# A change to a kernel

A Trainium2 kernel in raw Bass. Each change is traced through the code before it is run; then its result is given, and at the end why.

## The inputs

From the reference program:

~~~python
kernel_name = 'mk_gnn_resnorm_d4_gnn_r16_0c8bf1'
~~~

The reference program's inputs, by name, type and shape:

~~~text
x: float32 [6250, 256]
src: int32 [106250]
dst: int32 [106250]
edge_weight: float32 [106250]
L0_gnn_weight: float32 [256, 256]
L0_gnn_attn_l: float32 [4, 64]
L0_gnn_attn_r: float32 [4, 64]
L1_gnn_W: float32 [256, 256]
L2_gnn_W1: float32 [256, 256]
L2_gnn_b1: float32 [256]
L2_gnn_W2: float32 [256, 256]
L2_gnn_b2: float32 [256]
L3_gnn_W: float32 [256, 256]
~~~

## The kernel

This version passes the check below. Parts that the changes do not touch are left out, as marked.

~~~python
from contextlib import ExitStack
import concourse.bass as bass
from concourse import mybir
F32 = mybir.dt.float32
F32R = mybir.dt.float32r
BF16 = mybir.dt.bfloat16
I32 = mybir.dt.int32
U32 = mybir.dt.uint32
ALU = mybir.AluOpType
ACT = mybir.ActivationFunctionType
AX = mybir.AxisListType
N, D, E = 6250, 256, 106250
P = 128
NBK = 49
LAST = N - (NBK - 1) * P
EC = 831
ETAIL = E - (P - 1) * EC
NC = 18
# ... lines 19 to 21 left out
NPR = 25
NPOS = NPR + 1
# ... lines 24 to 26 left out
NDW = max(ND.values())
NBW = NBK - NDW
PITCH = 17
CB, NB = 2, 4
NBT = (NPOS + CB - 1) // CB
AHEAD, LEAD, SLACK = 6, 28, 24
EPS = 1e-5
NG, NM, NX = 7, 4, 4
# ... lines 35 to 38 left out
DB = 7
NDEG = (EC + 7) // 8
ROW_AT, WINDOW_AT, TURN_AT = 3, 8, (14, 15, 16)
DIGIT_AT = (22, 23, 24, 25, 26, 27, 28)
DEGREE_AT, ROOT_AT = 37, 44
# ... lines 44 to 50 stand in the diff
NHEAD = 2 * len(HEAD)
class Lane:
    def __init__(self, e):
        self.e, self.past = e, {}
    def wait_ge(self, sem, value):
        if value > self.past.get(sem, 0):
            self.past[sem] = value
            self.e.wait_ge(sem, value)
# ... lines 59 to 64 left out
def follow_first(groups, blocks_before):
    V_, S_, T_ = [], [], []
# ... lines 67 to 108 left out
def follow_late():
    V_, S_, T_ = [], [], []
# ... lines 111 to 166 left out
    done = [(NC * (b + 1), b) for b in range(chunks_of(p) // NC)]
    for i in range(NBK - chunks_of(p) // NC):
        done.append((min(k for k in range(chunks_of(p) + 1) if dense_of(p, k) >= NBK * (i + 1)), NB0[p] + i))
# ... lines 170 to 172 left out
def follow_pass(p):
    V_, S_, T_ = [], [], []
    for k, b in complete(p):
# ... lines 176 to 184 left out
        else:
# ... lines 186 to 189 left out
            S_.append((k, ("root", b)))
# ... lines 191 to 194 left out
            S_.append((k, ("normalize", b)))
            k += 1
        T_ += [(k, ("turn", b)), (k + 2, ("multiply", b))]
        S_ += [(k + 1, ("turned", b)), (k + 3, ("table", b))]
    return by_due(V_), by_due(S_), by_due(T_)
# ... lines 200 to 204 left out
def last_place(b, pair):
    return max(j for j in range(NPOS) if pair_at(b, j) == pair)
def build_order():
    dense = {(2 * d + 1) * NBK // (2 * NDW): NBW + d for d in range(NDW)}
    others = iter(range(NBW))
    return [dense[i] if i in dense else next(others) for i in range(NBK)]
BORDER = build_order()
def build_steps():
    V_, S_, T_ = [], [], []
# ... lines 214 to 222 stand in the diff
            T_.append((k + c * 14 // NC, ("permute", i, c)))
        S_.append((k + 15, ("cells", i)))
        k += 18
        for j in range(NPOS):
            at_ = k + j * PITCH // NPOS
            if j % CB == 0:
                V_.append((at_, ("pairhot", i, j // CB)))
                if b >= NBW:
                    S_.append((at_ + 1, ("third", i, j // CB)))
            T_.append((at_ + 1, ("pair", i, j)))
            pair = pair_at(b, j)
            whole = j == last_place(b, pair) and (pair % 2 == 1 or pair == NPR - 1)
            if whole:
                S_.append((at_ + 2, ("keep", i, pair // 2)))
            if b >= NBW:
                T_.append((at_ + 2, ("weigh", i, j)))
                if whole:
                    S_.append((at_ + 3, ("keepw", i, pair // 2)))
    V_.append((PITCH * NBK + NC, ("bad",)))
    return by_due(V_), by_due(S_), by_due(T_)
BUILD = build_steps()
def head_steps():
    V_, S_, T_ = [], [], []
# ... lines 246 to 260 left out
        for d, step in BUILD[engine]:
            out[d].append(step)
    if p == 3:
        for k, step in HEAD_STEPS[engine]:
# ... lines 265 to 283 left out
def general(nc, ctx, a, out, XS, TAB, settled):
    sb = lambda n, s, d=F32: ctx.enter_context(nc.sbuf_tensor(n, s, d))
# ... lines 286 to 303 left out
    GP = [ctx.enter_context(nc.psum_tensor(f"GP{i}", [P, 512], F32)) for i in range(8)]
# ... lines 305 to 309 left out
    pe0, n_ = {}, 2
# ... lines 311 to 315 left out
    at = {}
    part = lambda j: GP[j // 2][:, (j % 2) * D:(j % 2 + 1) * D]
    scale = {1: gd[0], 2: gd[1], 3: gd[1], 4: gd[2]}
    def vector(e):
        n = [0]
        def done(ins, name=None):
            ins.then_inc(s_gv, 1)
            n[0] += 1
            if name is not None:
                at[name] = n[0]
# ... lines 326 to 347 left out
        def sums(item, key, idx, weighted, take):
            for g, blocks in enumerate(groups):
                step(e.tensor_scalar, gkg[:, :], key[:, :], float(-g * GB * P), None, ALU.add, name=(item, g))
                base, p0 = n[0], pe0[item] + g * (EC + 1) + 1
                with e.Fori(0, EC) as i:
# ... lines 353 to 356 left out
                    e.wait_ge(s_gv, i * 4 + (base + 3))
                    if weighted:
                        e.tensor_scalar(gM[:, :], giota[:, :], gkc[:, 0:1], gR[:, 1:2], ALU.is_equal, ALU.mult).then_inc(s_gv, 1)
                    else:
                        e.tensor_scalar(gM[:, :], giota[:, :], gkc[:, 0:1], None, ALU.is_equal).then_inc(s_gv, 1)
# ... lines 362 to 430 left out
    def tensor(e):
# ... lines 432 to 441 left out
        def sums(item, rows, width):
            for g, blocks in enumerate(groups):
                base = at[item, g]
                e.wait_ge(s_gv, base)
                for i in range(7):
                    ins = e.matmul(GP[i][:, :], gz[:, 0:P], gz[:, :], start=True, stop=True)
                ins.then_inc(s_gp, 1)
                with e.Fori(0, EC) as i:
                    e.wait_ge(s_gv, i * 4 + (base + 4))
                    if item[0] == "sum":
                        e.wait_ge(s_gg[item[1]], i * 16 + 16 * (g * EC + 1))
                    for j in range(len(blocks)):
                        ins = e.matmul(part(j)[:, 0:width], gM[:, j * P:(j + 1) * P], rows[:, 0:width], start=False, stop=True,
                                       skip_group_check=True)
                    ins.then_inc(s_gp, 1)
# ... lines 457 to 472 left out
    def gpsimd(e):
        e.wait_ge(s_gv, at["begin"])
        e.iota(giota[:, :], [[1, GB * P]], base=0, channel_multiplier=0, allow_small_or_imprecise_dtypes=True).then_inc(s_gi, 1)
        e.iota(gpid[:, :], [[1, 1]], base=0, channel_multiplier=1, allow_small_or_imprecise_dtypes=True).then_inc(s_gi, 1)
        e.memset(gone[:, :], 1.0).then_inc(s_gq, 1)
        for q in (1, 2, 3, 4):
            e.wait_ge(s_gs, 16 * NBK * q)
            e.wait_ge(s_gz, 16 * 4)
            for g in range(len(groups)):
                base = at[("sum", q), g]
                with e.Fori(0, EC) as i:
                    e.wait_ge(s_gv, i * 4 + (base + 3))
# ... lines 485 to 492 left out
        for t_, n_ in ((gki[0], "dst"), (gki[1], "src"), (gw, "edge_weight")):
# ... lines 494 to 497 left out
        for t_, n_ in zip(gW, ("L1_gnn_W", "L2_gnn_W1", "L2_gnn_W2", "L3_gnn_W")):
            dma(t_[:, :, :], a[n_].rearrange("(t p) d -> p t d", p=P), s_gd)
        for t_, n_ in zip(gb, ("L2_gnn_b1", "L2_gnn_b2")):
# ... lines 501 to 512 left out
def program(nc, a, out):
# ... lines 514 to 519 left out
    with ExitStack() as ctx:
        flag = ctx.enter_context(nc.sbuf_tensor("flag", [1, 1], I32))
        named = {}
        def sem(n):
            if n not in named:
                named[n] = ctx.enter_context(nc.semaphore(n))
            return named[n]
# ... lines 527 to 529 left out
        sb = tiles(whole)
        X = sb("X", [P, NBK, D])
# ... lines 532 to 535 left out
        d1, d2, d3 = (sb(f"d{i}", [P, NBK]) for i in range(3))
        rstd = rq[4]
        bank = [whole.enter_context(nc.psum_tensor(f"PS{i}", [P, 512], F32)) for i in range(8)]
        PA, PT, PH, PR, PC = bank[0:2], bank[2], bank[3], bank[4], bank[5]
        PB = [bank[6], bank[7]]
        half = lambda t_, i: t_[:, (i % 2) * D:(i % 2 + 1) * D]
# ... lines 542 to 544 left out
        sb = tiles(last)
        HH = sb("HH", [P, 2, NBK, D], F32R)
# ... lines 547 to 550 left out
        sb = tiles(passes)
        H = sb("H", [P, NBK, D])
        rows4 = ExitStack()
        sb = tiles(rows4)
# ... lines 555 to 557 left out
        sb = tiles(early)
        win = sb("win", [P, 3, HC * P], I32)
        fst, rowi = sb("fst", [P, 2], I32), sb("rowi", [P, 1], U32)
        fstf, row98, o98, part, thr = (sb(n_, [P, 1]) for n_ in ("fstf", "row98", "o98", "part", "thr"))
        irep16 = sb("irep16", [P, 16, 6], BF16)
        dhb = [sb(f"dhb{i}", [P, 3 * DB, 16, 6], BF16) for i in range(2)]
# ... lines 564 to 569 stand in the diff
        dsum = sb("dsum", [P, NBK, 8])
        W1 = sb("Wt0", [P, 2, D])
        al, alb = sb("al", [P, NBK, 4]), sb("alb", [P, NBK, 4])
        amx, asum = sb("amx", [P, NBK]), sb("asum", [P, NBK])
        srcN, dstN = sb("srcN", [P, NBK], U32), sb("dstN", [P, NBK], U32)
        cnt = sb("cnt", [P, 2 * NBK])
        off98, pi = sb("off98", [P, 1]), [sb(f"pi{i}", [P, 1], I32) for i in range(3)]
        st98, sti = sb("st98", [P, 1]), sb("sti", [P, 1], U32)
        degI, dkI = sb("degI", [P, NBK]), sb("dkI", [P, NBK])
        keyi = sb("keyi", [P, EC], I32)
        early.close()
        late = ExitStack()
        sb = tiles(late)
        keyS = sb("keyS", [P, EC], I32)
        tS = [sb(f"tS{i}", [P, EC], I32) for i in range(2)]
        hi, lof = sb("hi", [P, EC], BF16), sb("lof", [P, EC], BF16)
        irep2, irep49 = sb("irep2", [P, P, 2], BF16), sb("irep49", [P, NBK, 8], BF16)
# ... lines 587 to 597 stand in the diff
        atp = [sb(f"atp{i}", [P, 512], BF16) for i in range(4)]
        wdoh = [sb(f"wdoh{i}", [P, 3, P, CB], BF16) for i in range(NB)]
        awp = [sb(f"awp{i}", [P, 512]) for i in range(3)]
        atf = [sb(f"atf{i}", [P, 512]) for i in range(2)]
        fill = sb("fill", [P, FILL_B])
        pay2 = sb("pay2", [P, NBK, 2, NC], BF16)
        pieces = ExitStack()
        sb = tiles(pieces)
        aw = [sb(f"aw{i}", [P, 7, P]) for i in range(NAW)]
        pieces.close()
        sb = tiles(passes)
        slots = sb("slots", [P, NBK, NC])
        clb = [sb(f"clb{i}", [P, 5, NPOS], BF16) for i in range(2)]
        clf = [sb(f"clf{i}", [P, NPOS]) for i in range(2)]
        clw = [sb(f"clw{i}", [P, NPOS]) for i in range(2)]
        payw = sb("payw", [P, NDW, 3, NC], BF16)
# ... lines 614 to 619 stand in the diff
        onehots = ExitStack()
        M = [tiles(onehots)(f"M{i}", [P, P]) for i in range(NM)]
        onehots.close()
        Mr = [sb(f"Mr{i}", [P, P], F32R) for i in range(NM)]
# ... lines 624 to 636 left out
        R = [sb(f"R{i}", [P, 2 * D], F32R) for i in range(NR - 1)]
        turned2 = ExitStack()
        xT += [tiles(turned2)(f"xT{i}", [P, 2, P]) for i in range(NX // 2, NX)]
        turned2.close()
        R.append(sb(f"R{NR - 1}", [P, 2 * D], F32R))
        tot, bad, ok = sb("tot", [P, 1]), sb("bad", [P, 1]), sb("ok", [P, 2])
        rt = [sb(f"rt{i}", [P, NBK]) for i in range(4)]
# ... lines 644 to 649 stand in the diff
        KW = win[0:2 * NBK, 2, :].bitcast(F32)
        s_v = sem("s_v")
        at = {}
        s_io, s_tr, s_xt, s_pj, s_ev = sem("s_io"), sem("s_tr"), sem("s_xt"), sem("s_pj"), sem("s_ev")
        s_mm, s_nt, s_st, s_wn, s_tot = sem("s_mm"), sem("s_nt"), sem("s_st"), sem("s_wn"), sem("s_tot")
# ... lines 655 to 660 stand in the diff
        s_el, s_e4 = [sem(f"s_el{i}") for i in range(4)], sem("s_e4")
        s_la = [sem(f"s_la{i}") for i in range(NAW)]
        s_t3, s_h3 = [sem(f"s_t3{i}") for i in range(2)], [sem(f"s_h3{i}") for i in range(8)]
        s_dgs, s_sq3, s_bad, s_w4, s_wt = sem("s_dgs"), sem("s_sq3"), sem("s_bad"), sem("s_w4"), sem("s_wt")
        s_cv, s_ca, s_p4, s_ld = sem("s_cv"), sem("s_ca"), sem("s_p4"), [sem(f"s_ld{i}") for i in range(3)]
        s_tb = [None] + [sem(f"s_tb{i}") for i in range(1, 4)]
        s_g = [sem(f"s_g{i}") for i in range(NG)]
        s_xs, s_out = sem("s_xs"), sem("s_out")
        L = {n: sem(f"l_{n}") for n in ("w0", "dst0", "dst1", "row", "atl", "atr", "sN", "sNt", "dN", "dNt", "src", "win",
                                        "W1", "W2", "W3", "W4", "b1", "b2")}
        l_x = [sem(f"l_x{i}") for i in range(9)]
# ... lines 672 to 716 left out
        def built(w):
# ... lines 718 to 723 left out
            w.wait_ge(s_pc, NPOS * NBK)
            w.wait_ge(s_wg, NPOS * NDW)
# ... lines 726 to 746 left out
        SET = [[PR, PC, PB[0], PB[1]], [PA[0], PA[1], PT, PH]]
        def vector(e):
            w = Lane(e)
            n = [0]
            def done(ins, name=None):
                ins.then_inc(s_v, 1)
                n[0] += 1
                if name is not None:
                    at[name] = n[0]
                return n[0]
            def after(*names):
                for name in names:
                    w.wait_ge(s_v, at[name])
# ... lines 760 to 774 left out
            w.wait_ge(s_io, 2)
# ... lines 776 to 785 left out
            done(e.tensor_copy(srcN[:, :], PA[0][:, 64:64 + NBK]), "srcN")
            done(e.tensor_scalar(off98[:, :], pid[:, :], float(NBK) - 0.5, float(HC * P), ALU.is_ge, ALU.mult), "off98")
            w.wait_ge(s_io, 4)
# ... lines 789 to 796 left out
            done(e.scalar_tensor_tensor(out=thr[:, :], in0=pid[:, :], scalar=float(P), in1=thr[:, :], op0=ALU.mult, op1=ALU.add), "thr")
# ... lines 798 to 806 left out
            for t in range(2):
                for col, vec in ((256, atr), (260, atl)):
# ... lines 809 to 811 left out
                    done(e.tensor_reduce(W0[:, t, col:col + 4], heads(wtmp[:, :]), AX.X, ALU.add), "wa")
# ... lines 813 to 816 left out
            done(e.tensor_scalar(pi[2][:, :], pi[1][:, :], 8, None, ALU.logical_shift_right), "pi2")
# ... lines 818 to 821 left out
            for i in range(8):
                if i:
                    w.wait_ge(s_v, n[0])
                    done(e.tensor_scalar(rt[0][:, i:i + 1], rt[0][:, i - 1:i], 16.0, None, ALU.add))
                w.wait_ge(s_v, n[0])
# ... lines 827 to 832 stand in the diff
            after("keyf", "thr")
            done(e.tensor_scalar(junk[0:98, :], keyf[0:98, :], thr[0:98, 0:1], 0.0, ALU.is_lt, ALU.add, accum_out=part[0:98, :]), "part")
            after("part")
            done(e.tensor_scalar(st98[0:98, :], part[0:98, :], o98[0:98, 0:1], float(E - SPAN), ALU.add, ALU.min), "st98")
            after("st98", "off98")
            done(e.tensor_tensor(sti[0:98, :], st98[0:98, :], off98[0:98, :], ALU.add), "sti")
            def soft(g, i):
# ... lines 840 to 842 left out
                bc = lambda t_: t_[:, s7].unsqueeze(2).to_broadcast([P, n7, 4])
# ... lines 844 to 848 left out
                elif i == 1:
                    done(e.tensor_reduce(amx[:, s7], A_, AX.X, ALU.max), ("soft", g, 1))
                elif i == 2:
                    done(e.tensor_tensor(B_, A_, bc(amx), ALU.subtract), ("soft", g, 2))
                elif i == 3:
                    w.wait_ge(s_ex, g + 1)
                    done(e.tensor_reduce(asum[:, s7], A_, AX.X, ALU.add), ("soft", g, 3))
# ... lines 856 to 933 left out
            done(e.scalar_tensor_tensor(out=flat(cell), in0=vm, scalar=-64.0, in1=t0, op0=ALU.mult, op1=ALU.add), "cell")
# ... lines 935 to 938 left out
            done(e.tensor_scalar(pay2[:, :, 1, :], dlo[:, :, :], 1.0, None, ALU.add), "pay1")
# ... lines 940 to 990 left out
            done(e.tensor_tensor(d1[:, :], d1[:, :], dkI[:, :], ALU.mult), "d1")
# ... lines 992 to 1057 left out
            def onehot(p, k):
# ... lines 1059 to 1061 left out
                if p == 1:
                    ins = e.tensor_scalar(M[m % NM][:, :], iot[:, :], dlo[:, b, c:c + 1], None, ALU.is_equal)
                else:
                    ins = e.tensor_scalar(Mr[m % NM][:, :], iot[:, :], dlo[:, b, c:c + 1], None, ALU.is_equal)
                done(ins, ("M", m))
                if p > 1:
                    slot, _ = gather_of(pass_gather(p, k))
                    both = R[m % NR]
                    w.wait_ge(s_rw, m - NK + 1)
                    done(e.scalar_tensor_tensor(out=both[:, D:2 * D], in0=G[slot][:, 0:D], scalar=wD[:, b, c:c + 1],
                                                in1=both[:, 0:D].bitcast(F32), op0=ALU.mult, op1=ALU.subtract), ("low", m))
            def degrees(i):
# ... lines 1074 to 1076 left out
                w.wait_ge(s_dgs, i - 1)
                for q in range(0, g, 2):
                    g2 = min(2, g - q)
                    done(e.tensor_tensor(column_pair(B, q)[:, :, 0:g2], irep2[:, :, 0:g2],
# ... lines 1081 to 1086 stand in the diff
                if kind == "low":
                    low(i)
                    return
                b = BORDER[i] if kind not in ("deg", "dinv") else i
                own, j = b // 2, i % 2
                if kind == "pieces":
                    done(e.tensor_copy(payw[:, :, 0, :], wD[:, NBW:NBK, :]), "piece0")
                    after("piece0")
                    done(e.tensor_tensor(wrest[:, :, :], wD[:, NBW:NBK, :], payw[:, :, 0, :], ALU.subtract), "rest0")
                    after("rest0")
                    done(e.tensor_copy(payw[:, :, 1, :], wrest[:, :, :]), "piece1")
                    after("piece1")
                    done(e.tensor_tensor(wrest[:, :, :], wrest[:, :, :], payw[:, :, 1, :], ALU.subtract), "rest1")
                    after("rest1")
                    done(e.tensor_copy(payw[:, :, 2, :], wrest[:, :, :]), "piece2")
# ... lines 1102 to 1149 stand in the diff
                    w.wait_ge(s_pm, NC * (i - 1) + c + 1)
                    done(e.tensor_scalar(S[:, c, :], iob[:, 0:P], slots[:, b, c:c + 1], None, ALU.is_equal), ("place", i, c))
                elif kind == "pairhot":
                    n_ = NBT * i + step[2]
                    j0 = CB * step[2]
                    g = min(CB, NPOS - j0)
                    value = lambda q, m_: clb[j][:, q, j0:j0 + g].unsqueeze(1).to_broadcast([P, m_, g])
                    w.wait_ge(s_ce, i + 1)
                    if n_ >= NB:
                        before = n_ - NB
                        w.wait_ge(s_pc, batch_end(before))
                        if BORDER[before // NBT] >= NBW:
                            w.wait_ge(s_wg, batch_end(before) - NPOS * (before // NBT - weighed_before(before // NBT)))
                    done(e.tensor_tensor(doh[n_ % NB][:, :, 0:g], irepD[:, :, 0:g], value(1, P), ALU.is_equal), ("doh", n_))
                    for q in range(g):
                        done(e.tensor_scalar(soh[n_ % NB][:, q, :], iob[:, :], clf[j][:, j0 + q:j0 + q + 1], None, ALU.is_equal),
                             ("pairhot", n_))
                    if b >= NBW:
                        after(("doh", n_))
                        done(e.tensor_tensor(wdoh[n_ % NB][:, 0:2, :, 0:g], doh[n_ % NB][:, :, 0:g].unsqueeze(1).to_broadcast([P, 2, P, g]),
                                             clb[j][:, 2:4, j0:j0 + g].unsqueeze(2).to_broadcast([P, 2, P, g]), ALU.mult), ("weighted", n_))
                elif kind == "bad":
                    after(("place", NBK - 1, NC - 1))
                    done(e.tensor_scalar(slots[:, :, :], slots[:, :, :], 127.5, 0.0, ALU.is_ge, ALU.add, accum_out=bad[:, :]), "bad")
# ... lines 1174 to 1186 left out
                elif kind == "deg":
                    if b == 0:
                        w.wait_ge(s_io, 9)
# ... lines 1190 to 1207 left out
            def low(q):
                b = HEAD_BLOCKS[q]
                w.wait_ge(s_hi, q + 1)
                e.tensor_tensor(HH[:, 1, b, :], H4[:, b, :], HH[:, 0, b, :].bitcast(F32), ALU.subtract).then_inc(s_lo, 1)
# ... lines 1212 to 1272 left out
        def scalar(e):
# ... lines 1274 to 1283 left out
            def turned(i):
# ... lines 1285 to 1287 left out
                e.copy(xT_of(i)[:, :, :].rearrange("p t n -> p (t n)"), turns(i)[:, 0:D]).then_inc(s_xt, 1)
            def rows(b):
                w.wait_ge(s_pj, b + 1)
                e.copy(H[:, b, :], PB[b % 2][:, 0:D])
                e.copy(alb[:, b, :], PB[b % 2][:, D:D + 4]).then_inc(s_ev, 1)
            def table(p, b):
                i = PLACE[p - 1][b]
                w.wait_ge(s_pj, project_at(p, i) + 1)
                if p == 1:
                    w.wait_ge(s_v, max(at["d1"], at["mix", b]))
# ... lines 1298 to 1310 left out
            def normalize(p, b, name):
                w.wait_ge(s_v, at["nmr", p, name])
                e.activation(X[:, b, :], X[:, b, :], ACT.Identity, bias=nmr[:, b:b + 1], scale=rstd[:, b, 0:1]).then_inc(s_nm, 1)
# ... lines 1314 to 1359 left out
            e.copy(W4[:, 0, 0:D], PT[:, 0:D])
            e.copy(W4[:, 1, 0:D], PA[1][:, 0:D]).then_inc(s_w4, 1)
            def weight_column(k):
# ... lines 1363 to 1365 left out
                e.copy(G[slot][:, D:D + 1], wD[:, k // NC, k % NC:k % NC + 1]).then_inc(s_wc, 1)
            def weighted_rows(p, k):
# ... lines 1368 to 1373 left out
                e.activation(R[m % NR][:, 0:D], G[slot][:, 0:D], ACT.Copy, scale=wD[:, k // NC, k % NC:k % NC + 1]).then_inc(s_rw, 1)
            def high(q):
                b = HEAD_BLOCKS[q]
                w.wait_ge(s_dn, DN0[4])
                w.wait_ge(s_v, at["own", 3, b])
                w.wait_ge(s_ev, project_of(4, b) + 1)
                e.copy(HH[:, 0, b, :], H4[:, b, :]).then_inc(s_hi, 1)
# ... lines 1381 to 1386 stand in the diff
                    w.wait_ge(s_pm, NC * (i + 1))
                    if i >= 2:
                        n_ = NBT * (i - 1) - 1
                        w.wait_ge(s_v, max(at["pairhot", n_], at.get(("weighted", n_), 0)))
                    e.copy(clf[i % 2][:, :], PC[:, 0:NPOS])
                    if q_ == 5:
                        e.copy(clw[i % 2][:, :], PC[:, 4 * NPOS:5 * NPOS])
                    e.copy(clb[i % 2][:, 0:q_, :].rearrange("p k t -> p (k t)"), PC[:, 0:q_ * NPOS]).then_inc(s_ce, 1)
                elif step[0] == "third":
# ... lines 1396 to 1399 left out
                    for q in range(min(CB, NPOS - j0)):
                        ins = e.activation(wdoh[n_ % NB][:, 2, :, q], doh[n_ % NB][:, :, q], ACT.Copy, scale=clw[i % 2][:, j0 + q:j0 + q + 1])
                    ins.then_inc(s_tw, 1)
                elif step[0] == "keep":
                    i, m_ = step[1], step[2]
                    n_ = i * (NSG - 1) + m_ - 1
                    wid = 512 if m_ < NSG - 1 else D
                    w.wait_ge(s_pc, i * NPOS + last_place(BORDER[i], min(2 * m_ + 1, NPR - 1)) + 1)
                    if m_ == 0:
                        w.wait_ge(s_af[i % 2], 16 * (i // 2))
                        e.copy(atf[i % 2][:, :], fill_bank(*step)[:, :]).then_inc(s_ar, 1)
                    else:
                        w.wait_ge(s_ap[n_ % 4], 16 * (n_ // 4))
                        e.copy(atp[n_ % 4][:, 0:wid], fill_bank(*step)[:, 0:wid]).then_inc(s_ar, 1)
                elif step[0] == "keepw":
                    i, m_ = step[1], step[2]
                    n_ = weighed_before(i) * NSG + m_
                    wid = 512 if m_ < NSG - 1 else D
                    w.wait_ge(s_wg, weighed_before(i) * NPOS + last_place(BORDER[i], min(2 * m_ + 1, NPR - 1)) + 1)
                    w.wait_ge(s_wp[n_ % 3], 16 * (n_ // 3))
                    e.copy(awp[n_ % 3][:, 0:wid], fill_bank(*step)[:, 0:wid]).then_inc(s_kw, 1)
# ... lines 1421 to 1449 left out
            def cast(j):
# ... lines 1451 to 1453 left out
                e.copy(cr[(j + 1) % 2][:, :, 0:wide(g)], br[j % 3][:, :, 0:wide(g)]).then_inc(s_ca, 1)
# ... lines 1455 to 1473 left out
        def tensor(e):
# ... lines 1475 to 1504 left out
            def windows(q):
# ... lines 1506 to 1511 left out
                for i, c in enumerate(range(5) if q % 2 == 0 else range(5, HC)):
                    ins = e.transpose((PH, PR)[q % 2][:, i * 98:(i + 1) * 98], src_[:, c * P:(c + 1) * P], ident[0:98, 0:98])
                ins.then_inc(s_wn, 1)
            def digits(r):
# ... lines 1516 to 1518 left out
                for b in range(DB):
                    for i in range(3):
                        q = 3 * b + i
                        ins = e.matmul((PC, PR)[r % 2][0:96, b * 48:(b + 1) * 48], dhb[r % 2][:, q, :, :].rearrange("p t i -> p (t i)"),
                                       dha[r % 2][:, q, :, :].rearrange("p t i -> p (t i)"), start=i == 0, stop=i == 2)
                ins.then_inc(s_dg, 1)
# ... lines 1525 to 1529 left out
            for b in range(NBK):
# ... lines 1531 to 1536 left out
                if b == DEGREE_AT:
                    w.wait_ge(s_v, max(at["dsum"], at["pick8"], at["mask6"]))
                    for i in range(8):
                        ins = e.matmul(PC[:, 0:NBK], pick8[0:96, i, :], dsum[0:96, :, i], start=i == 0, stop=i == 7)
                    ins.then_inc(s_ds, 1)
                    w.wait_ge(s_v, at["tot"])
                    e.matmul(PR[:, 0:1], ones[:, :], tot[:, :], start=True, stop=True).then_inc(s_tot, 1)
# ... lines 1544 to 1551 left out
            def follow(p, step):
                kind, b = step
                if kind == "turn":
# ... lines 1555 to 1558 left out
                    turn(turn_of(p + 1, b), hb[PLACE[2][b] % 3] if p == 2 else X[:, b, :])
# ... lines 1560 to 1569 left out
            for i in range(2):
                for j in range(2):
                    ins = e.transpose((PT, PA[1])[i][:, j * P:(j + 1) * P], W4r[:, j, i * P:(i + 1) * P], ident[:, :])
            ins.then_inc(s_wt, 1)
            def behind_(step):
# ... lines 1575 to 1577 left out
                    degrees(i)
                    return
                if kind == "head":
                    head(i)
# ... lines 1582 to 1606 stand in the diff
                    ps = half(fill_bank("keep", i, pair // 2), pair)
                    w.wait_ge(s_v, at["pairhot", n_])
                    fill_free(w, "keep", i, pair // 2)
                    d_, s_ = doh[n_ % NB][:, :, q], soh[n_ % NB][:, q, :]
                    if j == own:
                        e.matmul(ps, d_, s_, start=True, stop=False)
                        ins = e.matmul(ps[:, (b % 2) * P:(b % 2 + 1) * P], identb[:, :], identb[:, :], start=False, stop=False)
                    else:
                        ins = e.matmul(ps, d_, s_, start=j != own + 1, stop=True)
                    ins.then_inc(s_pc, 1)
                elif kind == "weigh":
# ... lines 1618 to 1623 left out
                    for h in range(2):
                        for t in range(3):
                            ins = e.matmul(ps[:, h * P:(h + 1) * P], soh[n_ % NB][:, q, h * P:(h + 1) * P], wdoh[n_ % NB][:, t, :, q],
                                           start=j != own + 1 and h == 0 and t == 0, stop=t == 2, skip_group_check=True)
                    ins.then_inc(s_wg, 1)
                elif kind == "bad":
                    w.wait_ge(s_v, at["bad"])
                    w.wait_ge(s_ce, NBK)
                    e.matmul(PC[:, 0:1], ones[:, :], bad[:, :], start=True, stop=True).then_inc(s_bad, 1)
            def degrees(n_):
# ... lines 1634 to 1639 left out
                for i in range(g):
                    ins = e.matmul(PR[:, 0:NBK], column_pair(B, i)[:, :, i % 2], oh[:, :, i], start=c0 + i == 0, stop=c0 + i == EC - 1)
                ins.then_inc(s_dgs, 1)
            def unit(p, u):
# ... lines 1644 to 1657 left out
                ins = e.matmul(ps, aw[n_ % NAW][:, s_ % 7, :], H[:, s_, :], start=s_ == 0, stop=s_ == NBK - 1)
                if s_ % 7 == 6:
                    ins.then_inc(s_dn, 1)
            def head(n):
                i, part = HEAD[n // 2], HEAD_PARTS[n % 2]
# ... lines 1663 to 1666 left out
                w.wait_ge(s_lo, n // 2 * PB_ + part[-1] + 1)
                for bb in part:
                    for s in range(4):
                        ins = e.matmul(SET[0][s][:, :], cr[counts][:, bb, s * P:(s + 1) * P], HH[:, :, i * PB_ + bb, :],
                                       start=n == 0 and bb == 0, stop=n == NHEAD - 1 and bb == PB_ - 1)
                ins.then_inc(s_e4, 1)
            def aggregate(p):
                other = behind(p, 2)
                end = chunks_of(p)
                for k in range(end):
# ... lines 1677 to 1696 left out
                    else:
                        e.matmul(ps, Mr[m % NM][:, :], R[m % NR][:, :], start=c == 0, stop=c == NC - 1).then_inc(s_mm, 1)
# ... lines 1699 to 1714 left out
            def piece(j):
# ... lines 1716 to 1719 left out
                for bb in range(PB_):
                    b = i * PB_ + bb
                    for s in blocks_of(g):
                        ins = e.matmul(SET[g % 2][s % 4][:, :], cr[(j + 1) % 2][:, bb, (s % 4) * P:(s % 4 + 1) * P], HH[:, :, b, :],
                                       start=b == 0, stop=b == NBK - 1)
                ins.then_inc(s_p4, 1)
# ... lines 1726 to 1735 left out
        def gpsimd(e):
            w = Lane(e)
            io = lambda t_, pat, base=0, cm=0: e.iota(t_, pat, base=base, channel_multiplier=cm,
                                                      allow_small_or_imprecise_dtypes=True).then_inc(s_io, 1)
            io(iot[:, :], [[1, P]])
# ... lines 1741 to 1746 stand in the diff
                if i >= NG:
                    slot_free(w, i)
                ids = (dstN, srcN)[i % 2]
                e.indirect_dma_start(G[slot][:, 0:D], None, a["x"],
                                     bass.IndirectOffsetOnAxis(ap=ids[:, i // 2:i // 2 + 1], axis=0)).then_inc(s_g[slot], 16)
            for b in range(NBK):
# ... lines 1753 to 1756 left out
                if b == WINDOW_AT:
                    w.wait_ge(s_v, at["sti"])
                    for t_, n_ in ((KD, "dst"), (KS, "src"), (KW, "edge_weight")):
                        e.indirect_dma_start(t_, None, a[n_].rearrange("(n o) -> n o", o=1),
                                             bass.IndirectOffsetOnAxis(ap=sti[0:98, 0:1], axis=0)).then_inc(L["win"], 16)
# ... lines 1762 to 1768 stand in the diff
                w.wait_ge(s_v, at["nmr", 0, GROUPS[GROUP_OF[b]]])
                e.tensor_scalar(X[:, b, :], X[:, b, :], rstd[:, b, 0:1], nmr[:, b:b + 1], ALU.mult, ALU.add).then_inc(s_ng, 1)
            def aggregate(p):
# ... lines 1772 to 1776 left out
                for k in range(chunks_of(p)):
# ... lines 1778 to 1781 left out
                    if p == 2 and k == 8:
                        w.wait_ge(s_v, at["pad"])
                        io(irep2[:, :, :], [[1, P], [0, 2]])
                        io(irep49[:, :, :], [[1, NBK], [0, 8]])
# ... lines 1786 to 1790 left out
        def sync(e):
# ... lines 1792 to 1811 left out
            def keep(kind, i, m_):
                b = BORDER[i]
                wid = 512 if m_ < NSG - 1 else D
                w.wait_ge(*kept(kind, i, m_))
# ... lines 1816 to 1824 left out
            def load(p, n_):
# ... lines 1826 to 1851 left out
            def reload(r):
                w.wait_ge(s_dn, (ND[2] - 1) * 7 + min(r, 6) + 1)
                w.wait_ge(s_v, max(at["own", 2, b] for b in (range(7 * r, min(7 * r + 7, NBK - 1)) if r < 7 else [NBK - 1])))
# ... lines 1855 to 1877 left out
            def load_head(n):
                b0, part = HEAD[n // 2] * PB_, HEAD_PARTS[n % 2]
# ... lines 1880 to 1936 left out
~~~

## The check

Each version is built for the chip and then run in the instruction-level simulator with its race detector on. The run must end, and the outputs must be finite and agree with the reference within bounds. A version can fail by a data race, a semaphore race, a deadlock, NaN or inf, wrong values, a read of memory that it has not written, or a refusal by the build. The simulator fills memory that was never written with NaN and refuses most reads of bytes that still belong to an earlier tile.

## Change 1, to the kernel above

~~~diff
--- before.py
+++ after.py
@@ -44,7 +44,9 @@
 EARLY_AT = ((7, 14, 18), (24, 36, 39), (37, 43, 46), (45, 48, 48))
 NSG, PB_ = 13, 7
 NAW, NR = 4, 3
-FILL_B, FILL_C = 1208, 290
+FILL_B, FILL_C = 866, 10
+TW = 4
+TG = [range(c, min(c + TW, NC)) for c in range(0, NC, TW)]
 HEAD = (0, 1, 2, 5, 6, 3, 4)
 HEAD_BLOCKS = [PB_ * i + j for i in HEAD for j in range(PB_)]
 HEAD_PARTS = [range(0, 4), range(4, PB_)]
@@ -214,9 +216,11 @@
     V_.append((3, ("pieces",)))
     for i, b in enumerate(BORDER):
         k = PITCH * i
+        S_.append((max(k - 2, 0), ("dup", i)))
         V_ += [(k, ("cellhot", i)), (k + 7, ("pick", i)), (k + 8, ("pack", i)), (k + 9, ("over", i)), (k + 10, ("less", i)),
                (k + 11, ("slots", i)), (k + PITCH - 1, ("load", i))]
-        T_ += [(k + 1 + j, ("rank", i, j)) for j in range(3)]
+        T_ += [(k + 1, ("totals", i)), (k + 4, ("rank", i))]
+        S_.append((k + 2, ("totals", i)))
         k += PITCH
         for c in range(NC):
             V_.append((k - 1 + c * 14 // NC, ("place", i, c)))
@@ -564,6 +568,7 @@
         dha = [sb(f"dha{i}", [P, 3 * DB, 8, 6], BF16) for i in range(2)]
         adig, bdig = sb("adig", [P, NBK, NC], BF16), sb("bdig", [P, NBK, NC], BF16)
         ti = sb("ti", [P, NBK, NC], I32)
+        tj = sb("tj", [P, 26, NC], I32)
         pick8 = sb("pick8", [P, 8, P])
         mask6 = sb("mask6", [P, 8, 6])
         m6 = sb("m6", [P, DB, 48])
@@ -587,11 +592,13 @@
         big = [sb(f"big{i}", [P, 8 * (P + NBK)], BF16) for i in range(2)]
         late.close()
         sb = tiles(passes)
-        irep25 = sb("irep25", [P, NPR, NC], BF16)
+        celltab = sb("celltab", [P, NPR, NPOS], BF16)
         iob, irepD = sb("iob", [P, D], BF16), sb("irepD", [P, P, CB], BF16)
-        OH = [sb(f"OH{i}", [P, NPOS, NC], BF16) for i in range(2)]
-        OHP = sb("OHP", [P, 5, NPOS, NC], BF16)
-        sel, slot0 = sb("sel", [P, NPOS, NC]), sb("slot0", [P, NC])
+        OH = [sb(f"OH{i}", [P, NC, NPOS], BF16) for i in range(2)]
+        OHP = sb("OHP", [P, NC, 5, NPOS], BF16)
+        sel, slot0 = sb("sel", [P, NC, NPOS]), sb("slot0", [P, NC])
+        celld = [sb(f"celld{i}", [P, NC, 2], BF16) for i in range(2)]
+        payd = [sb(f"payd{i}", [P, NC, 5, 2], BF16) for i in range(2)]
         S = sb("S", [P, NC, P], BF16)
         soh = [sb(f"soh{i}", [P, CB, D], BF16) for i in range(NB)]
         doh = [sb(f"doh{i}", [P, P, CB], BF16) for i in range(NB)]
@@ -614,6 +621,8 @@
         wrest = sb("wrest", [P, NDW, NC])
         cell = sb("cell", [P, NBK, NC], BF16)
         lowerb, onesb, identb = (sb(n_, [P, P], BF16) for n_ in ("lowerb", "onesb", "identb"))
+        prefix = sb("prefix", [P, NC * NPOS], BF16)
+        counted = [sb(f"counted{i}", [P, len(TG)], BF16) for i in range(2)]
         fill2 = sb("fill2", [P, FILL_C])
         W2 = sb("Wt1", [P, 2, D])
         G = [sb(f"G{i}", [P, D + 1]) for i in range(NG)]
@@ -644,6 +653,7 @@
         rs = rt
         degS = sb("degS", [P, NBK])
         nodes = win[:, 2, 0:2 * P].rearrange("p (i n) -> p i n", i=2)
+        apart, turns_ = (t_[:, 0:26, :].rearrange("p b c -> p (b c)") for t_ in (ti, tj))
         junk = win[:, 0, 0:EC].bitcast(BF16)[:, 0:EC]
         heads = lambda t_: t_.rearrange("p (h d) -> p h d", h=4)
         KD, KS = (win[0:2 * NBK, i, :] for i in range(2))
@@ -655,6 +665,7 @@
         s_rw, s_ng, s_tw = sem("s_rw"), sem("s_ng"), sem("s_tw")
         s_dg, s_ds, s_sqd, s_ex, s_sq, s_nm, s_hid = (sem(n_) for n_ in ("s_dg", "s_ds", "s_sqd", "s_ex", "s_sq", "s_nm", "s_hid"))
         s_rk, s_pm, s_ce, s_pc, s_ar = sem("s_rk"), sem("s_pm"), sem("s_ce"), sem("s_pc"), sem("s_ar")
+        s_tc, s_te, s_ct, s_du = (sem(n_) for n_ in ("s_tc", "s_te", "s_ct", "s_du"))
         s_wg, s_kw, s_wc, s_dn, s_lo, s_hi = (sem(n_) for n_ in ("s_wg", "s_kw", "s_wc", "s_dn", "s_lo", "s_hi"))
         s_ap, s_wp = [sem(f"s_ap{i}") for i in range(4)], [sem(f"s_wp{i}") for i in range(3)]
         s_af = [sem(f"s_af{i}") for i in range(2)]
@@ -827,6 +838,16 @@
                 done(e.tensor_scalar(pick8[:, i, :], iot[:, :], rt[0][:, i:i + 1], None, ALU.is_equal), "pick8")
             done(e.tensor_scalar(mask6[:, :, :], iot[:, 0:6].unsqueeze(1).to_broadcast([P, 8, 6]), rt[1][:, 0:1], None,
                                  ALU.is_equal), "mask6")
+            w.wait_ge(s_io, 5)
+            after("thr")
+            done(e.tensor_scalar(turns_, apart, 2521, None, ALU.mult), "pr0")
+            after("pr0")
+            done(e.tensor_scalar(turns_, turns_, 16, None, ALU.logical_shift_right), "pr1")
+            after("pr1")
+            done(e.scalar_tensor_tensor(out=prefix[:, :], in0=turns_, scalar=float(NPOS), in1=apart, op0=ALU.mult, op1=ALU.is_equal), "pr2")
+            after("pr2")
+            done(e.scalar_tensor_tensor(out=prefix[:, :], in0=apart, scalar=float(TW * NPOS), in1=prefix[:, :], op0=ALU.is_gt, op1=ALU.mult),
+                 "prefix")
             w.wait_ge(L["row"], 16)
             keyf = keyi[:, :].bitcast(F32)
             done(e.tensor_copy(keyf[0:98, :], keyi[0:98, :]), "keyf")
@@ -1081,6 +1102,7 @@
                                          lof[:, c0 + q:c0 + q + g2].unsqueeze(1).to_broadcast([P, P, g2]), ALU.is_equal))
                 done(e.tensor_tensor(oh, irep49[:, :, 0:g], hi[:, c0:c0 + g].unsqueeze(1).to_broadcast([P, NBK, g]),
                                      ALU.is_equal), ("degS", i))
+            twos = lambda t_: t_.rearrange("p c (t v) -> p c t v", v=2)
             def behind_(step):
                 kind = step[0]
                 i = step[1] if len(step) > 1 else 0
@@ -1102,48 +1124,44 @@
                 elif kind == "cellhot":
                     O_ = OH[j]
                     if i == 0:
+                        w.wait_ge(s_ct, NPR + 2)
                         w.wait_ge(s_io, 7)
                         w.wait_ge(s_ev, project_of(1, NBK - 1) + 1)
-                        after("cell", "pay1", "dsum", "d1")
+                        after("dsum", "d1")
                     if i >= 2:
                         w.wait_ge(s_rk, i - 1)
                         after(("load", i - 2))
-                    done(e.memset(O_[:, own + 1, :], 0.0))
-                    if own + 2 < NPOS:
-                        done(e.tensor_tensor(O_[:, own + 2:NPOS, :], irep25[:, own + 1:NPR, :],
-                                             cell[:, b, :].unsqueeze(1).to_broadcast([P, NPR - own - 1, NC]), ALU.is_equal))
-                    done(e.tensor_tensor(O_[:, 0:own + 1, :], irep25[:, 0:own + 1, :],
-                                         cell[:, b, :].unsqueeze(1).to_broadcast([P, own + 1, NC]), ALU.is_equal), ("cellhot", i))
+                    w.wait_ge(s_du, i + 1)
+                    done(e.tensor_tensor(twos(O_[:, :, :]), twos(celltab[:, own, :].unsqueeze(1).to_broadcast([P, NC, NPOS])),
+                                         celld[j][:, :, :].unsqueeze(2).to_broadcast([P, NC, NPOS // 2, 2]), ALU.is_equal), ("cellhot", i))
                 elif kind == "pick":
                     w.wait_ge(s_rk, i + 1)
                     if i:
                         after(("pack", i - 1))
-                    done(e.tensor_tensor(sel[:, :, :], PR[:, 0:NPOS * NC].rearrange("p (t c) -> p t c", c=NC), OH[j][:, :, :],
+                    done(e.tensor_tensor(sel[:, :, :], PR[:, 0:NPOS * NC].rearrange("p (c t) -> p c t", t=NPOS), OH[j][:, :, :],
                                          ALU.mult), ("pick", i))
                 elif kind == "pack":
                     after(("pick", i))
                     if i:
                         after(("slots", i - 1))
-                    done(e.tensor_reduce(slot0[:, :], sel[:, :, :].rearrange("p t c -> p c t"), AX.X, ALU.add), ("pack", i))
+                    done(e.tensor_reduce(slot0[:, :], sel[:, :, :], AX.X, ALU.add), ("pack", i))
                 elif kind == "over":
                     after(("pack", i))
-                    done(e.scalar_tensor_tensor(out=OH[j][:, own + 1, :], in0=slot0[:, :], scalar=127.5, in1=OH[j][:, own, :],
+                    done(e.scalar_tensor_tensor(out=OH[j][:, :, own + 1], in0=slot0[:, :], scalar=127.5, in1=OH[j][:, :, own],
                                                 op0=ALU.is_ge, op1=ALU.mult), ("over", i))
                 elif kind == "less":
                     after(("over", i))
-                    done(e.tensor_tensor(OH[j][:, own, :], OH[j][:, own, :], OH[j][:, own + 1, :], ALU.subtract), ("less", i))
+                    done(e.tensor_tensor(OH[j][:, :, own], OH[j][:, :, own], OH[j][:, :, own + 1], ALU.subtract), ("less", i))
                 elif kind == "slots":
-                    done(e.scalar_tensor_tensor(out=slots[:, b, :], in0=OH[j][:, own + 1, :], scalar=-128.0, in1=slot0[:, :],
+                    done(e.scalar_tensor_tensor(out=slots[:, b, :], in0=OH[j][:, :, own + 1], scalar=-128.0, in1=slot0[:, :],
                                                 op0=ALU.mult, op1=ALU.add), ("slots", i))
                 elif kind == "load":
                     after(("less", i))
                     w.wait_ge(s_pm, NC * i)
-                    spread_ = lambda t_, n_: (t_.unsqueeze(2).to_broadcast([P, n_, NPOS, NC]),
-                                              OH[j][:, :, :].unsqueeze(1).to_broadcast([P, n_, NPOS, NC]))
-                    if b >= NBW:
-                        after("piece2")
-                        done(e.tensor_tensor(OHP[:, 2:5, :, :], *spread_(payw[:, b - NBW, :, :], 3), ALU.mult))
-                    done(e.tensor_tensor(OHP[:, 0:2, :, :], *spread_(pay2[:, b, :, :], 2), ALU.mult), ("load", i))
+                    q_ = 5 if b >= NBW else 2
+                    for q in range(q_):
+                        done(e.tensor_tensor(twos(OHP[:, :, q, :]), payd[j][:, :, q, :].unsqueeze(2).to_broadcast([P, NC, NPOS // 2, 2]),
+                                             twos(OH[j][:, :, :]), ALU.mult), ("load", i))
                 elif kind == "place":
                     c = step[2]
                     after(("slots", i))
@@ -1381,6 +1399,20 @@
             def behind_(step):
                 if step[0] == "high":
                     high(step[1])
+                elif step[0] == "dup":
+                    i, b = step[1], BORDER[step[1]]
+                    w.wait_ge(s_v, max(at["load", i - 2] if i >= 2 else 0, at["cell"], at["pay1"], at["piece2"] if b >= NBW else 0))
+                    e.copy(celld[i % 2][:, :, :], cell[:, b, :].unsqueeze(2).to_broadcast([P, NC, 2]))
+                    if b >= NBW:
+                        e.copy(payd[i % 2][:, :, 2:5, :], payw[:, b - NBW, :, :].rearrange("p q c -> p c q").unsqueeze(3).to_broadcast([P, NC, 3, 2]))
+                    e.copy(payd[i % 2][:, :, 0:2, :], pay2[:, b, :, :].rearrange("p q c -> p c q").unsqueeze(3).to_broadcast([P, NC, 2, 2])).then_inc(s_du, 1)
+                elif step[0] == "totals":
+                    i = step[1]
+                    w.wait_ge(s_tc, i + 1)
+                    w.wait_ge(s_rk, i - 1)
+                    e.copy(counted[i % 2][0:TW * NPOS, 0:len(TG) - 1], PR[0:TW * NPOS, NPOS * NC:NPOS * NC + len(TG) - 1])
+                    m_ = len(TG[-1]) * NPOS
+                    e.copy(counted[i % 2][0:m_, len(TG) - 1:len(TG)], PR[0:m_, NPOS * NC + len(TG) - 1:NPOS * NC + len(TG)]).then_inc(s_te, 1)
                 elif step[0] == "cells":
                     i = step[1]
                     q_ = 5 if BORDER[i] >= NBW else 2
@@ -1582,25 +1614,32 @@
                     return
                 b = BORDER[i]
                 own = b // 2
-                if kind == "rank":
-                    O_, part = OH[i % 2], step[2]
+                if kind == "totals":
+                    O_ = OH[i % 2]
                     w.wait_ge(s_v, at["cellhot", i])
                     if i:
                         w.wait_ge(s_v, at["pick", i - 1])
-                    R = PR[:, 0:NPOS * NC].rearrange("p (t c) -> p t c", c=NC)
-                    if part == 0:
-                        e.matmul(PR[:, 0:NPOS * NC], lowerb[:, :], O_[:, :, :], start=True, stop=False)
-                    for c in range(6 * part, min(6 * part + 6, NC - 1)):
-                        ins = e.matmul(R[:, :, c + 1:NC], onesb[:, :], O_[:, :, c:c + 1].to_broadcast([P, NPOS, NC - 1 - c]),
-                                       start=False, stop=c == NC - 2)
-                    if part == 2:
-                        ins.then_inc(s_rk, 1)
+                    for t, g in enumerate(TG):
+                        m_ = len(g) * NPOS
+                        ins = e.matmul(PR[0:m_, NPOS * NC + t:NPOS * NC + t + 1], O_[:, g[0]:g[-1] + 1, :].rearrange("p c t -> p (c t)"),
+                                       onesb[:, 0:1], start=True, stop=True)
+                    ins.then_inc(s_tc, 1)
+                elif kind == "rank":
+                    O_ = OH[i % 2]
+                    w.wait_ge(s_v, at["prefix"])
+                    w.wait_ge(s_te, i + 1)
+                    e.matmul(PR[:, 0:NPOS * NC], lowerb[:, :], O_[:, :, :], start=True, stop=False)
+                    for t, g in enumerate(TG):
+                        m_, n_ = len(g) * NPOS, (NC - g[0]) * NPOS
+                        ins = e.matmul(PR[:, (g[0] + 1) * NPOS:NC * NPOS], counted[i % 2][0:m_, t:t + 1].to_broadcast([m_, P]),
+                                       prefix[0:m_, NPOS:n_], start=False, stop=t == len(TG) - 1)
+                    ins.then_inc(s_rk, 1)
                 elif kind == "permute":
                     c = step[2]
                     q_ = 5 if b >= NBW else 2
                     w.wait_ge(s_v, max(at["place", i, c], at["load", i]))
                     w.wait_ge(s_ce, i)
-                    e.matmul(PC[:, 0:q_ * NPOS], S[:, c, :], OHP[:, 0:q_, :, c], start=c == 0, stop=c == NC - 1).then_inc(s_pm, 1)
+                    e.matmul(PC[:, 0:q_ * NPOS], S[:, c, :], OHP[:, c, 0:q_, :], start=c == 0, stop=c == NC - 1).then_inc(s_pm, 1)
                 elif kind == "pair":
                     j = step[2]
                     pair, n_, q = pair_at(b, j), NBT * i + j // CB, j % CB
@@ -1741,6 +1780,7 @@
             io(pid[:, :], [[1, 1]], cm=1)
             io(base128[:, :], [[P, NBK]])
             io(irep16[:, :, :], [[1, 16], [0, 6]])
+            io(apart, [[1, NC * NPOS]], base=TW * NPOS, cm=-1)
             w.wait_ge(s_v, at["srcN"])
             def rows(i):
                 slot, _ = gather_of(i)
@@ -1762,7 +1802,13 @@
                 rows(2 * b)
                 rows(2 * b + 1)
             w.wait_ge(s_v, at["adig"])
-            io(irep25[:, :, :], [[1, NPR], [0, NC]], base=-64)
+            ct = lambda t_, pat, base: e.iota(t_, pat, base=base, channel_multiplier=0,
+                                              allow_small_or_imprecise_dtypes=True).then_inc(s_ct, 1)
+            ct(celltab[:, :, :], [[0, NPR], [1, NPOS]], -65)
+            w.wait_ge(s_ct, 1)
+            for o in range(NPR):
+                ct(celltab[:, o, 0:o + 1], [[1, o + 1]], -64)
+            ct(celltab[:, :, :].rearrange("p o t -> p (o t)")[:, 1:1 + (NPOS + 1) * (NPR - 1) + 1:NPOS + 1], [[0, NPR]], -100)
             io(iob[:, :], [[1, D]])
             io(irepD[:, :, :], [[1, P], [0, CB]], base=1)
             for b in SHARED:
~~~

### Trace

1. The diff in order.
 - FILL_B goes 1208→866 and FILL_C 290→10. TW=4 and TG (5 chunk groups) are new.
 - The schedule gains ("dup", i) and ("totals", i) on S. Three rank parts become totals plus rank on T.
 - `tj` joins the early stack.
 - `irep25` becomes `celltab`. OH, OHP and sel become chunk-major. `celld`, `payd`, `prefix` and `counted` are new.
 - `apart` and `turns_` are views of ti and tj. Semaphores s_tc, s_te, s_ct and s_du are new.
 - Vector builds prefix. cellhot, pick, pack, over, less, slots and load are reindexed.
 - Scalar copies duplicates and totals. Tensor gets the new rank algebra.
 - GpSimd gets one more early iota and 27 celltab iotas.

2. Do the s_io counts hold? Before: iot, pid, base128, irep16 = 4, then irep25, iob, irepD = 7, and irep2, irep49 = 9. Now apart is 5, iob 6, irepD 7, irep2 and irep49 8 and 9. The waits on 4, 7 and 9 keep their meaning. `w.wait_ge(s_io, 5)` covers apart.

3. Does celltab compare correctly? Base fill is t-65. For own=0, column 0 gives -64 and column 1 gets -100. For own=12, columns 0..12 hold -64..-52, column 13 is -100, and column 14 is -51, which is pair 13 minus 64. For own=24, column 25 is -100. The diagonal slice starts at 1 with step 27; the last index is 1+27*24=649, inside 650. s_ct totals 1+25+1=27=NPR+2. The diagonal positions are disjoint from the 25 prefix writes, and the base fill is waited for with s_ct ≥ 1. Integers to -100 are exact in BF16. Closed by `w.wait_ge(s_ct, NPR + 2)`.

4. Is prefix right? apart = 104+j-p. For a row p=(dc,t) the product requires apart divisible by 26 and apart > 104. The quotient test floor(x*2521/65536)*26==x: at x=104, 262184/65536=4; at x=571, floor is 21 and 546 differs from 571. At x=546, 1376466/65536=21.003, giving 21. Negative x fails the second factor. Largest product 571*2521=1439491 is below 2^24. For j=26, p=0: 130 > 104, so chunk 1 receives chunk 0. For p=26, j=26: 104 is not greater, so chunk 1 does not count itself. Closed. In place on turns_, the waits pr0, pr1 and pr2 separate the operations. Products larger than one cannot arise, since the comparison yields 0 or 1.

5. Rank on PE: group 0 has m_=104, PR columns 26..468 and prefix 26..468, both 442 wide. Group 4 has g=(16,17), m_=52, PR 442..468 and prefix 26..52, both 26 wide. Totals use columns 468..472 of one bank with start=True, then rank starts with start=True over 0..468. PSUM data survives a bit clear, and the copies are finished by s_te before rank. The copy reads rows 0..104 for columns 468..471 and rows 0..52 for 472, exactly what was written. counted holds integers up to 128, exact in BF16. Reuse of counted[i%2] waits on s_rk ≥ i-1, the rank of i-2. PR totals wait on `pick` i-1. Closed.

6. Duplicates: celld[j] is rewritten after `load` i-2, which follows cellhot i-2. payd for b ≥ NBW waits on piece2. s_du is incremented by the last copy; the scalar queue completes in order for the earlier ones. `load` writes q=0..4 for b ≥ NBW and q=0 and 1 for the other blocks, and names the last, and a wait for the last covers the earlier ones. The AP shapes are [P,18,13,2] on all sides. No fault.

7. Where do the tiles lie? Early and later passes tiles start at the same address: early closes, late opens and closes, then passes continues, and no printed line closes rows4 between. HC follows from NC: each block has two window rows, so 2*HC=18 and HC=9. With sizes rounded to 32 bytes, the passes tiles before fill in the old code are 928+1024+1920+4704+1888+96+4608+4096+2048+4096+6144+6144+4096=41792; fill 4832 puts pay2 at 46624. New: 1312+1024+1920+4704+1984+192+768+4608+4096+2048+4096+6144+6144+4096=43136; fill 3488 puts pay2 again at 46624. The agreement supports the rounding. pay2 covers 46624..50176.

8. What does early put there? Old: win 13824, small ones 224, irep16 192, dhb 8064, dha 4032, adig and bdig 3584, ti 3552 reach 33472. Then pick8 4096, mask6 192, m6 1344, dsum 1568, W1 2048, al/alb 1600, amx/asum 448 reach 44768. srcN and dstN end at 45216, cnt 45632, off98/pi 45760, st98/sti 45824, degI 46048, dkI 46272, keyi 49600. So old pay2 met keyi alone, and fill covered srcN through dkI.

9. New: tj adds 26*18*4=1872, rounded 1888, ahead of all these. srcN is 46656..46880, dstN to 47104, cnt to 47520, off98/pi to 47648, st98/sti to 47712, degI to 47936, dkI 47936..48160. All of them now lie inside pay2.

10. Are these dead when pay2 is written? The vector stream has `done(e.tensor_scalar(pay2[:, :, 1, :], ...), "pay1")`, and later in the same straight code `done(e.tensor_tensor(d1[:, :], d1[:, :], dkI[:, :], ALU.mult), "d1")`. dkI is read after pay2 is filled. Its writing line is left out. If it is written before pay1, pay2 destroys it and the degree factors are wrong. If it is written between, dkI lands on pay2 bytes 1312..1536, 72 bytes per block, hence blocks 18 to 21, and `dup` copies the damaged payloads. Each order harms one of them.

11. Does a semaphore rescue this? No; ordering cannot let two live values share bytes. Gathers also read srcN and dstN on gpsimd, and whether the last is ordered before pay1 rests on left-out lines, so a race is possible there as well.

12. prefix lies above 54816+2560, beyond early's end at 51488, so its early write meets no early tile. It does lie under aw, whose loads come after the build, as with the neighbouring slots.

13. Weighing: the new algebra and handshakes hold. The overlap of dkI with pay2 follows from the grown early stack beside a pay2 that stayed put. It corrupts degrees or payloads on every schedule. Damaged payloads change destination and source matches without touching `cell`, so the bad-slot count would not divert to the general path. The forecast is finite wrong results, with a race on srcN as the second possibility. The doubt lies in the unseen lines and the allocator's rounding.

Verdict before the run: it gives wrong values (chance of passing: 32 in 100).

### Result

The version read memory that it had not written, or went out of bounds.

~~~text
RuntimeError: Attempt to read data for sbuf tensor srcN (id: 55) accessed memory that's potentially conflicting with
  - pay2 (line 532, 
~~~

## Trying a fix

Steps 9 to 11 found this: the message's tensor srcN, at 46656..46880 by step 9, meets its pay2, at 46624..50176. The printed message is cut after line 532. The repair must return srcN through dkI below pay2; allocating tj after keyi shifts no earlier tile.

~~~diff
--- before.py
+++ after.py
@@ -569,5 +569,4 @@
         adig, bdig = sb("adig", [P, NBK, NC], BF16), sb("bdig", [P, NBK, NC], BF16)
         ti = sb("ti", [P, NBK, NC], I32)
-        tj = sb("tj", [P, 26, NC], I32)
         pick8 = sb("pick8", [P, 8, P])
         mask6 = sb("mask6", [P, 8, 6])
@@ -583,4 +582,5 @@
         degI, dkI = sb("degI", [P, NBK]), sb("dkI", [P, NBK])
         keyi = sb("keyi", [P, EC], I32)
+        tj = sb("tj", [P, 26, NC], I32)
         early.close()
         late = ExitStack()
~~~

srcN returns to 44768..44992, dkI ends at 46272, and the fill covers both. tj takes 49600..51488, under pay2 and slots, but Vector waits for pr2, its last reader, before either is written. The early end and the total stay. al now meets atf at 42720..43136; the projection wait in cellhot likely orders that. The new rank code, unreached so far, may hide a second fault. Chance of passing: 66 in 100.

The patched version passed the check.

The run confirms that moving `tj` behind `keyi` removes the conflict; the patched version was not run on a chip. The patch cures the fault: it moves bytes, adds no wait and gives up no part of the change. The new overlaps of `tj` with `pay2` and `slots`, and of `al` with `atf`, raised no error, though the forecast's order for `al` was a guess that rests on left-out lines. Its order for `tj` under `pay2` rests on them in part too: of the writes of `pay2` only the one of `pay2[:, :, 1, :]` is printed.

## Why change 1 failed

Most reads are refused where their bytes already belong to another tile; this rule is the check's own. Before the change the index tiles and `dkI` lay under `fill`, which no printed line writes.

A chip would be harmed too (not run): the code reads `dkI` for "d1" after writing "pay1", so either `pay2` destroys `dkI`, or the write of `dkI` damages `pay2`.

The trace in hindsight. Steps 7 to 9 recount correctly and reach the cause. The verdict went wrong in step 13, with "The forecast is finite wrong results". It assumed that the overlap would run on to the outputs. The check states that the simulator refuses most reads of bytes that still belong to an earlier tile, and step 11 had already noted that gathers read `srcN`. Both facts were available before the run and pointed to a refused read, which ends the run before any output is compared.

Step 13 also put the `dkI` collision first and called `srcN` "the second possibility", a race. The message met `srcN` first.

Step 10's damage to `dkI` or `pay2` is consistent with the layout, but no run shows it. The patched version does not have it: `dkI` returns to 46048..46272, under `fill`. Step 10's "blocks 18 to 21" counts the rounding of `dkI` as data: its 49 words are 196 bytes, at 1312..1508 of `pay2`, and meet blocks 18 to 20 only.

To carry over. When a change adds a tile to a stack whose bytes a later stack reuses, recompute which later tile each shifted tile now meets and whether it is still read or written once that tile is in use. In this simulator most such reads are refused before any wrong value reaches an output.
